# A change to a kernel

A Trainium2 kernel in Tile. Each change is traced through the code before it is run; then its result is given, and at the end why.

## The reference

~~~python
import numpy as np
import jax
import jax.numpy as jnp
def _softmax(x, axis=-1):
    return jax.nn.softmax(x, axis=axis)
def _gelu(x):
    return jax.nn.gelu(x, approximate=True)
def _silu(x):
    return jax.nn.silu(x)
def _sigmoid(x):
    return jax.nn.sigmoid(x)
def _layernorm(x, axis=-1, eps=1e-05):
    m = jnp.mean(x, axis=axis, keepdims=True)
    v = jnp.var(x, axis=axis, keepdims=True)
    return (x - m) / jnp.sqrt(v + eps)
def _scatter_add(tgt, idx, src, axis=0):
    return tgt.at[idx].add(src)
def _segment_sum(src, seg, n):
    return jax.ops.segment_sum(src, seg, n)
kernel_name = 'mk_recurrent_d1_jaxref_r4_831326'
def setup_inputs(seed: int=0):
    np.random.seed(seed)
    _w = jnp.asarray
    def _L0_attn_setup():
        import jax, jax.numpy as jnp
        import numpy as np
        from math import sqrt
        EMBED_DIM = 256
        NUM_HEADS = 16
        HEAD_DIM = EMBED_DIM // NUM_HEADS
        CAUSAL = True
        key = jax.random.key(seed)
        ks = jax.random.split(key, 5)
        B, S, E = (2, 512, EMBED_DIM)
        x = jax.random.normal(ks[0], (B, S, E), dtype=jnp.float32)
        scale = 1.0 / sqrt(E)
        Wq = jax.random.normal(ks[1], (E, E), dtype=jnp.float32) * scale
        Wk = jax.random.normal(ks[2], (E, E), dtype=jnp.float32) * scale
        Wv = jax.random.normal(ks[3], (E, E), dtype=jnp.float32) * scale
        Wo = jax.random.normal(ks[4], (E, E), dtype=jnp.float32) * scale
        return {'x': x, 'Wq': Wq, 'Wk': Wk, 'Wv': Wv, 'Wo': Wo}
    _L0_attn_in = _L0_attn_setup()
    def _L0_ffn_setup():
        import jax, jax.numpy as jnp
        import numpy as np
        DIM = 256
        HIDDEN = 768
        SCALE = 1.0 / 127.0
        def _dequant(w_int, dtype):
            return w_int.astype(dtype) * jnp.asarray(SCALE, dtype)
        key = jax.random.key(seed)
        k_x, k_g, k_u, k_d = jax.random.split(key, 4)
        x = jax.random.normal(k_x, (4, 512, DIM), dtype=jnp.float32)
        w_gate = jax.random.randint(k_g, (HIDDEN, DIM), -127, 128, dtype=jnp.int32)
        w_up = jax.random.randint(k_u, (HIDDEN, DIM), -127, 128, dtype=jnp.int32)
        w_down = jax.random.randint(k_d, (DIM, HIDDEN), -127, 128, dtype=jnp.int32)
        return {'x': x, 'w_gate': w_gate, 'w_up': w_up, 'w_down': w_down}
    _L0_ffn_in = _L0_ffn_setup()
    _d = {'L0_attn_x': _L0_attn_in['x'], 'L0_attn_Wq': _L0_attn_in['Wq'], 'L0_attn_Wk': _L0_attn_in['Wk'], 'L0_attn_Wv': _L0_attn_in['Wv'], 'L0_attn_Wo': _L0_attn_in['Wo'], 'L0_ffn_w_gate': _L0_ffn_in['w_gate'], 'L0_ffn_w_up': _L0_ffn_in['w_up'], 'L0_ffn_w_down': _L0_ffn_in['w_down']}
    _x0 = _d['L0_attn_x']
    _d['L0_attn_x'] = jax.random.normal(jax.random.fold_in(jax.random.key(seed), 1), (16, 512, 256), dtype=_x0.dtype)
    del _x0
    return _d
def reference(L0_attn_x, L0_attn_Wq, L0_attn_Wk, L0_attn_Wv, L0_attn_Wo, L0_ffn_w_gate, L0_ffn_w_up, L0_ffn_w_down):
    def _L0_attn_ref(x, Wq, Wk, Wv, Wo):
        import jax, jax.numpy as jnp
        import numpy as np
        from math import sqrt
        EMBED_DIM = 256
        NUM_HEADS = 16
        HEAD_DIM = EMBED_DIM // NUM_HEADS
        CAUSAL = True
        B, S, E = x.shape
        H, D = (NUM_HEADS, HEAD_DIM)
        def proj(W):
            y = jnp.einsum('bse,fe->bsf', x, W)
            return y.reshape(B, S, H, D).transpose(0, 2, 1, 3)
        q, k, v = (proj(Wq), proj(Wk), proj(Wv))
        scores = jnp.einsum('bhsd,bhtd->bhst', q, k)
        if CAUSAL:
            mask = jnp.triu(jnp.ones((S, S), dtype=bool), k=1)
            scores = jnp.where(mask, -jnp.inf, scores)
        attn = jax.nn.softmax(scores / sqrt(D), axis=-1)
        out = jnp.einsum('bhst,bhtd->bhsd', attn, v)
        out = out.transpose(0, 2, 1, 3).reshape(B, S, E)
        return jnp.einsum('bse,fe->bsf', out, Wo)
    def _L0_ffn_ref(x, w_gate, w_up, w_down):
        import jax, jax.numpy as jnp
        import numpy as np
        DIM = 256
        HIDDEN = 768
        SCALE = 1.0 / 127.0
        def _dequant(w_int, dtype):
            return w_int.astype(dtype) * jnp.asarray(SCALE, dtype)
        wg = _dequant(w_gate, x.dtype)
        wu = _dequant(w_up, x.dtype)
        wd = _dequant(w_down, x.dtype)
        gate = jnp.einsum('bsd,hd->bsh', x, wg)
        up = jnp.einsum('bsd,hd->bsh', x, wu)
        h = jax.nn.silu(gate) * up
        return jnp.einsum('bsh,dh->bsd', h, wd)
    x = L0_attn_x
    xn = _layernorm(x, axis=-1)
    s = _L0_attn_ref(xn, L0_attn_Wq, L0_attn_Wk, L0_attn_Wv, L0_attn_Wo)
    g = _silu(_L0_ffn_ref(xn, L0_ffn_w_gate, L0_ffn_w_up, L0_ffn_w_down))
    x = x + s * g
    return x
_drawn_inputs = setup_inputs
def setup_inputs(seed=0):
    import zlib
    import numpy as np
    out = dict(_drawn_inputs(seed))
    spreads = {}
    factors = {}
    for name, (base, spread) in spreads.items():
        noise = np.random.default_rng([zlib.crc32(name.encode()), seed]).standard_normal(out[name].shape)
        drawn = base * np.exp(spread * noise) if base else spread * noise
        out[name] = jnp.asarray(drawn.astype(out[name].dtype))
    for name, factor in factors.items():
        out[name] = (out[name] * factor).astype(out[name].dtype)
    return out
~~~

## The kernel

This version passes the check below.

~~~python
from contextlib import ExitStack
import concourse.bass as bass
import concourse.tile as tile
from concourse import mybir
from concourse.masks import make_identity
from concourse._compat import with_exitstack
F32 = mybir.dt.float32
F32R = mybir.dt.float32r
I32 = mybir.dt.int32
AF = mybir.ActivationFunctionType
ALU = mybir.AluOpType
PSUM = bass.MemoryType.PSUM
DRAM = bass.MemoryType.DRAM
NH, HD, E, S, HID = 16, 16, 256, 512, 768
NB, NC, NHC = S // 128, E // 128, HID // 128
EPS = 1e-5
NEG = -3.0e37
BIG = 3.0e38
QSC = 1.0 / 127.0
MBANKS = (
    ((0, 3, 0),), ((1, 3, 0),), ((0, 2, 0), (0, 0, 384)), ((1, 2, 0), (1, 0, 384)),
    ((0, 1, 0), (1, 1, 256)),
)
EBANKS = (
    ((0, 0, 0, 512, 0),), ((1, 0, 0, 512, 0),),
    ((0, 1, 128, 512, 0), (0, 3, 384, 512, 384)), ((1, 1, 128, 512, 0), (1, 3, 384, 512, 384)),
    ((0, 2, 256, 512, 0), (1, 2, 384, 512, 256), (1, 2, 256, 384, 384)),
)
@with_exitstack
def tile_layer(ctx: ExitStack, tc: tile.TileContext, x, wq, wk, wv, wo, wg, wu, wd, out):
    nc = tc.nc
    BATCH = x.shape[0]
    const = ctx.enter_context(tc.tile_pool(name="const", bufs=1))
    ident = const.tile([128, 128], F32, name="ident")
    make_identity(nc, ident)
    tri = const.tile([128, 512], F32, name="tri")
    nc.gpsimd.memset(tri, 0.0)
    nc.gpsimd.affine_select(
        out=tri[:, 384:512], in_=tri[:, 384:512], pattern=[[-1, 128]],
        compare_op=ALU.is_ge, fill=NEG, base=0, channel_multiplier=1,
    )
    mhalf = const.tile([128, NB], F32, name="mhalf")
    nc.gpsimd.memset(mhalf, -0.5)
    wsp = {}
    wint = {}
    for name in ("q", "k", "v", "o"):
        wsp[name] = (
            const.tile([128, NC, E], F32R, name=f"w{name}h"),
            const.tile([128, NC, E], F32R, name=f"w{name}l"),
        )
    for name, n, f in (("g", NC, HID), ("u", NC, HID), ("d", NHC, E)):
        wint[name] = const.tile([128, n, f], F32R, name=f"wi{name}")
    with tc.tile_pool(name="wload", bufs=2) as wl:
        for name, w in (("q", wq), ("k", wk), ("v", wv), ("o", wo)):
            raw = wl.tile([128, NC, E], F32, name="raw")
            nc.sync.dma_start(out=raw, in_=w.rearrange("(c p) f -> p c f", p=128))
            hi, lo = wsp[name]
            nc.scalar.copy(hi, raw)
            nc.vector.tensor_tensor(lo, raw, hi.bitcast(F32), ALU.subtract)
        for name, w in (("g", wg), ("u", wu), ("d", wd)):
            n = wint[name].shape[1]
            rawi = wl.tile([128, 1536], I32, name="rawi")
            rv = rawi.rearrange("p (c f) -> p c f", c=n)
            nc.sync.dma_start(out=rv, in_=w.rearrange("(c p) f -> p c f", p=128))
            nc.vector.tensor_copy(wint[name], rv)
    qst = [const.tile([128, 4, S], F32R, name=f"qst{i}") for i in range(2)]
    kst = [const.tile([128, 4, S], F32R, name=f"kst{i}") for i in range(2)]
    vst = [const.tile([128, NB, 8, 32], F32, name=f"vst{i}") for i in range(4)]
    for t in vst:
        nc.gpsimd.memset(t, 1.0)
    for t in kst:
        for a in range(2):
            nc.sync.dma_start(
                out=t[64 * a + 48 : 64 * a + 49].rearrange("p a s -> p (a s)").bitcast(F32),
                in_=vst[0][0:2].rearrange("p a b c -> p (a b c)"),
            )
    dr = ctx.enter_context(tc.tile_pool(name="dr", bufs=2, space=DRAM))
    xp = ctx.enter_context(tc.tile_pool(name="xp", bufs=3))
    xnp = ctx.enter_context(tc.tile_pool(name="xnp", bufs=1))
    xtp = ctx.enter_context(tc.tile_pool(name="xtp", bufs=2))
    evp = ctx.enter_context(tc.tile_pool(name="evp", bufs=5))
    sm = ctx.enter_context(tc.tile_pool(name="sm", bufs=2))
    pp = ctx.enter_context(tc.tile_pool(name="pp", bufs=3))
    nrm = ctx.enter_context(tc.tile_pool(name="nrm", bufs=1))
    ffp = ctx.enter_context(tc.tile_pool(name="ffp", bufs=2))
    hp_ = ctx.enter_context(tc.tile_pool(name="hp", bufs=1))
    yp = ctx.enter_context(tc.tile_pool(name="yp", bufs=1))
    ps_m = ctx.enter_context(tc.tile_pool(name="ps_m", bufs=2, space=PSUM))
    ps_e = ctx.enter_context(tc.tile_pool(name="ps_e", bufs=2, space=PSUM))
    ps_v = ctx.enter_context(tc.tile_pool(name="ps_v", bufs=1, space=PSUM))
    ps_g = ctx.enter_context(tc.tile_pool(name="ps_g", bufs=3, space=PSUM))
    junk = const.tile([128, S], F32, name="junk")
    def split3(ps, terms):
        n = len(terms)
        for i, (l, r) in enumerate(terms):
            nc.tensor.matmul(ps, l, r, start=(i == 0), stop=(i == n - 1))
    def stage_a(b):
        xt = xp.tile([128, NB, E], F32, name="xt")
        nc.sync.dma_start(out=xt, in_=x[b].rearrange("(i p) e -> p i e", p=128))
        st6 = sm.tile([128, NB, 6], F32, name="st6")
        mv = sm.tile([128, NB, 2], F32, name="mv")
        for i in range(NB):
            nc.vector.bn_stats(out=st6[:, i, :], in_=xt[:, i, :])
            nc.vector.bn_aggr(out=mv[:, i, :], in_=st6[:, i, :])
        ve = sm.tile([128, NB], F32, name="ve")
        nc.gpsimd.tensor_scalar(ve, mv[:, :, 1], EPS, None, ALU.add)
        rstd = sm.tile([128, NB], F32, name="rstd")
        nc.gpsimd.tensor_tensor(rstd, ve, mhalf, ALU.pow)
        xn = xnp.tile([128, NB, E], F32, name="xn")
        for i in range(NB):
            nc.vector.tensor_scalar(
                xn[:, i, :], xt[:, i, :], mv[:, i, 0:1], rstd[:, i : i + 1],
                ALU.subtract, ALU.mult,
            )
        xh = xtp.tile([128, NC, S], F32R, name="xh")
        xl = xtp.tile([128, NC, S], F32R, name="xl")
        for c in range(NC):
            ps = ps_g.tile([128, 512], F32, name="psg")
            for i in range(NB):
                nc.tensor.transpose(
                    ps[:, i * 128 : (i + 1) * 128], xn[:, i, c * 128 : (c + 1) * 128], ident
                )
            nc.scalar.copy(xh[:, c, :], ps)
            nc.vector.tensor_tensor(xl[:, c, :], ps, xh[:, c, :].bitcast(F32), ALU.subtract)
        scr = {}
        for name in ("q", "k"):
            wh, wl_ = wsp[name]
            sc = dr.tile([NH, 2, HD, S], F32, name=f"sc{name}")
            scr[name] = sc
            for c in range(NC):
                fs = slice(c * 128, (c + 1) * 128)
                ps = ps_g.tile([128, 512], F32, name="psg")
                terms = []
                for ec in range(NC):
                    terms += [
                        (wh[:, ec, fs], xh[:, ec, :]),
                        (wh[:, ec, fs], xl[:, ec, :]),
                        (wl_[:, ec, fs], xh[:, ec, :]),
                    ]
                split3(ps, terms)
                eh = evp.tile([128, S], F32R, name="ev")
                nc.scalar.copy(eh, ps)
                el = evp.tile([128, S], F32R, name="ev")
                nc.vector.tensor_tensor(el, ps, eh.bitcast(F32), ALU.subtract)
                nc.sync.dma_start(out=sc[8 * c : 8 * c + 8, 0], in_=eh.bitcast(F32))
                nc.sync.dma_start(out=sc[8 * c : 8 * c + 8, 1], in_=el.bitcast(F32))
        wh, wl_ = wsp["v"]
        vv = [vst[(2 * b + hf) % 4] for hf in range(2)]
        for ip in range(2):
            ps = ps_g.tile([128, 512], F32, name="psg")
            for k in range(2):
                ts_ = slice((2 * ip + k) * 128, (2 * ip + k + 1) * 128)
                terms = []
                for ec in range(NC):
                    terms += [
                        (xh[:, ec, ts_], wh[:, ec, :]),
                        (xh[:, ec, ts_], wl_[:, ec, :]),
                        (xl[:, ec, ts_], wh[:, ec, :]),
                    ]
                split3(ps[:, k * 256 : (k + 1) * 256], terms)
            pv4 = ps.rearrange("p (k h d) -> p k h d", k=2, d=HD)
            for hf in range(2):
                nc.scalar.copy(
                    vv[hf][:, 2 * ip : 2 * ip + 2, :, 0:HD], pv4[:, :, 8 * hf : 8 * hf + 8, :]
                )
        return xt, xh, xl, scr, vv
    def load_stack(scr, hf, slot):
        qs, ks = qst[slot], kst[slot]
        vq = scr["q"].rearrange("(f p a) r d s -> f a (r d) p s", f=2, a=2)
        vk = scr["k"].rearrange("(f p a) r d s -> f a (r d) p s", f=2, a=2)
        for a in range(2):
            o = 64 * a
            nc.sync.dma_start(out=qs[o : o + 32].bitcast(F32), in_=vq[hf, a])
            nc.sync.dma_start(out=qs[o + 32 : o + 48].bitcast(F32), in_=vq[hf, a, 0:16])
            nc.sync.dma_start(out=ks[o : o + 16].bitcast(F32), in_=vk[hf, a, 0:16])
            nc.sync.dma_start(out=ks[o + 16 : o + 48].bitcast(F32), in_=vk[hf, a])
        return qs, ks
    def stage_m(qs, ks):
        mt = sm.tile([128, 32], F32, name="mt")
        for g in range(2):
            p0 = 2 * g
            for grp in MBANKS:
                tiles = [ps_m.tile([128, 512], F32, name="psm") for a in range(2)]
                for h, i, off in grp:
                    n = 128 * (i + 1)
                    for a in range(2):
                        o = 64 * a
                        nc.tensor.matmul(
                            tiles[a][:, off : off + n],
                            qs[o : o + 48, p0 + h, i * 128 : (i + 1) * 128],
                            ks[o : o + 48, p0 + h, 0:n],
                            start=True, stop=True,
                        )
                for h, i, off in grp:
                    n = 128 * (i + 1)
                    for a in range(2):
                        col = a * 16 + (p0 + h) * 4 + i
                        nc.vector.tensor_tensor_reduce(
                            out=junk[:, 0:n], in0=tiles[a][:, off : off + n],
                            in1=tri[:, 512 - n : 512], scale=-1.0, scalar=BIG,
                            op0=ALU.add, op1=ALU.min, accum_out=mt[:, col : col + 1],
                        )
        pst = ps_g.tile([32, 128], F32, name="psg")
        nc.tensor.transpose(pst, mt, ident)
        mrow = sm.tile([32, 128], F32R, name="mrow")
        nc.scalar.copy(mrow, pst)
        for a in range(2):
            nc.sync.dma_start(
                out=qs[64 * a + 48 : 64 * a + 49]
                .rearrange("o p (i s) -> o (p i) s", s=128).bitcast(F32),
                in_=mrow[16 * a : 16 * a + 16, :].bitcast(F32),
            )
    def stage_e(qs, ks, vv, scp, hf):
        for g in range(2):
            p0 = 2 * g
            pt = [pp.tile([128, 5, 512], F32, name="pt") for a in range(2)]
            for bank, grp in enumerate(EBANKS):
                tiles = [ps_e.tile([128, 512], F32, name="pse") for a in range(2)]
                for h, j, s0, s1, off in grp:
                    for a in range(2):
                        o = 64 * a
                        nc.tensor.matmul(
                            tiles[a][:, off : off + s1 - s0],
                            ks[o : o + 49, p0 + h, j * 128 : (j + 1) * 128],
                            qs[o : o + 49, p0 + h, s0:s1],
                            start=True, stop=True,
                        )
                for a in range(2):
                    nc.scalar.activation(pt[a][:, bank, :], tiles[a], AF.Exp, scale=0.25)
            for a in range(2):
                for v, nb in ((pt[a][:, 0:5, 0:128], 5), (pt[a][:, 2:5, 384:512], 3)):
                    nc.gpsimd.affine_select(
                        out=v, in_=v, pattern=[[0, nb], [1, 128]],
                        compare_op=ALU.is_ge, fill=0.0, base=0, channel_multiplier=-1,
                    )
            pv = ps_v.tile([128, 512], F32, name="psv")
            for j in range(NB):
                for h in range(2):
                    for a in range(2):
                        c = 2 * h + a
                        for bank, grp in enumerate(EBANKS):
                            for hh, jj, s0, s1, off in grp:
                                if (hh, jj) == (h, j):
                                    nc.tensor.matmul(
                                        pv[32 * c : 32 * c + 32, s0:s1],
                                        vv[:, j, 4 * g + c, :],
                                        pt[a][:, bank, off : off + s1 - s0],
                                        start=(j == 0), stop=(j == NB - 1),
                                        tile_position=(0, 32 * c),
                                    )
            pvs = evp.tile([128, S], F32, name="pvs", bufs=2)
            nc.scalar.copy(pvs, pv)
            nc.sync.dma_start(out=scp[2 * hf + g].rearrange("c r s -> (c r) s"), in_=pvs)
    def stage_n(scp, xt, gt, b):
        oh = nrm.tile([128, NC, S], F32R, name="oh")
        ol = nrm.tile([128, NC, S], F32R, name="ol")
        for c in range(NC):
            num = nrm.tile([128, S], F32, name="num")
            den = nrm.tile([128, S], F32, name="den")
            v = scp[2 * c : 2 * c + 2].rearrange("g c r s -> (g c) r s")
            nc.sync.dma_start(out=num, in_=v[:, 0:16, :])
            nc.sync.dma_start(out=den, in_=v[:, 16:32, :])
            nc.vector.reciprocal(den, den)
            nc.vector.tensor_tensor(num, num, den, ALU.mult)
            nc.scalar.copy(oh[:, c, :], num)
            nc.gpsimd.tensor_tensor(ol[:, c, :], num, oh[:, c, :].bitcast(F32), ALU.subtract)
        wh, wl_ = wsp["o"]
        for ip in range(2):
            ps = ps_g.tile([128, 512], F32, name="psg")
            for k in range(2):
                ts_ = slice((2 * ip + k) * 128, (2 * ip + k + 1) * 128)
                terms = []
                for fc in range(NC):
                    terms += [
                        (oh[:, fc, ts_], wh[:, fc, :]),
                        (oh[:, fc, ts_], wl_[:, fc, :]),
                        (ol[:, fc, ts_], wh[:, fc, :]),
                    ]
                split3(ps[:, k * 256 : (k + 1) * 256], terms)
            go = gt[ip]
            gof = go.rearrange("p k e -> p (k e)")
            nc.vector.scalar_tensor_tensor(
                gof, gof, 0.25 * QSC * QSC * QSC, ps, ALU.mult, ALU.mult
            )
            nc.gpsimd.tensor_tensor(go, go, xt[:, 2 * ip : 2 * ip + 2, :], ALU.add)
            nc.sync.dma_start(
                out=out[b, 256 * ip : 256 * ip + 256].rearrange("(k p) e -> p k e", p=128),
                in_=go,
            )
    def stage_f(xh, xl):
        gt = []
        for t in range(2):
            ts2 = slice(256 * t, 256 * t + 256)
            hh = hp_.tile([128, NHC, 256], F32R, name="hh")
            hl = hp_.tile([128, NHC, 256], F32R, name="hl")
            for hc2 in range(NHC // 2):
                pgu = []
                for w in (wint["g"], wint["u"]):
                    ps = ps_g.tile([128, 2, 256], F32, name="psg")
                    pgu.append(ps)
                    for k in range(2):
                        hs = slice((2 * hc2 + k) * 128, (2 * hc2 + k + 1) * 128)
                        split3(ps[:, k, :], [
                            (w[:, ec, hs], xx[:, ec, ts2])
                            for ec in range(NC) for xx in (xh, xl)
                        ])
                th = ffp.tile([128, 2, 256], F32, name="th")
                nc.scalar.activation(th, pgu[0], AF.Tanh, scale=0.5 * QSC)
                h2 = ffp.tile([128, 2, 256], F32, name="h2")
                nc.vector.scalar_tensor_tensor(h2, th, 1.0, pgu[0], ALU.add, ALU.mult)
                nc.vector.tensor_tensor(h2, h2, pgu[1], ALU.mult)
                hv = slice(2 * hc2, 2 * hc2 + 2)
                nc.scalar.copy(hh[:, hv, :], h2)
                nc.gpsimd.tensor_tensor(hl[:, hv, :], h2, hh[:, hv, :].bitcast(F32), ALU.subtract)
            psy = ps_g.tile([128, 2, 256], F32, name="psg")
            for k in range(2):
                split3(psy[:, k, :], [
                    (ht[:, hc, k * 128 : (k + 1) * 128], wint["d"][:, hc, :])
                    for hc in range(NHC) for ht in (hh, hl)
                ])
            th = ffp.tile([128, 2, 256], F32, name="th")
            nc.scalar.activation(th, psy, AF.Tanh, scale=0.25 * QSC * QSC * QSC)
            go = yp.tile([128, 2, 256], F32, name="go", bufs=3)
            nc.vector.scalar_tensor_tensor(go, th, 1.0, psy, ALU.add, ALU.mult)
            gt.append(go)
        return gt
    nxt = stage_a(0)
    for b in range(BATCH):
        xt, xh, xl, scr, vv = nxt
        stacks = []
        for hf in range(2):
            st = load_stack(scr, hf, hf)
            stage_m(*st)
            stacks.append(st)
        if b + 1 < BATCH:
            nxt = stage_a(b + 1)
        scp = dr.tile([4, 4, 32, S], F32, name="scp")
        for hf in range(2):
            stage_e(*stacks[hf], vv[hf], scp, hf)
        gt = stage_f(xh, xl)
        stage_n(scp, xt, gt, b)
_NAMES = [
    "L0_attn_x", "L0_attn_Wq", "L0_attn_Wk", "L0_attn_Wv", "L0_attn_Wo",
    "L0_ffn_w_gate", "L0_ffn_w_up", "L0_ffn_w_down",
]
def kernel(**inputs):
    import numpy as np
    import concourse.bacc as bacc
    from concourse.bass_utils import run_bass_kernel_spmd
    nc = bacc.Bacc("TRN2", target_bir_lowering=False, num_devices=1)
    arrays, args = {}, []
    for name in _NAMES:
        a = np.asarray(inputs[name])
        if a.ndim == 2:
            a = a.T
        a = np.ascontiguousarray(a)
        arrays[f"in_{name}"] = a
        args.append(
            nc.dram_tensor(f"in_{name}", a.shape, mybir.dt.from_np(a.dtype), kind="ExternalInput").ap()
        )
    o = nc.dram_tensor("out_0", inputs["L0_attn_x"].shape, F32, kind="ExternalOutput").ap()
    with tile.TileContext(nc) as tc:
        tile_layer(tc, *args, o)
    r = run_bass_kernel_spmd(nc, [arrays], core_ids=[0])
    return r.results[0]["out_0"]
~~~

## The check

Each version is built for the chip and then run in the instruction-level simulator with its race detector on. The run must end, and the outputs must be finite and agree with the reference within bounds. A version can fail by a data race, a semaphore race, a deadlock, NaN or inf, wrong values, a read of memory that it has not written, or a refusal by the build. The simulator fills memory that was never written with NaN and refuses most reads of bytes that still belong to an earlier tile. Tile gives a tile its slot at its first write; tiles of one tag take their slots in the order in which the code first writes them, while other ready work may be reordered; a deadlock over slots is found when the kernel is built.

## Change 1, to the kernel above

~~~diff
--- before.py
+++ after.py
@@ -16,6 +16,7 @@
 EPS = 1e-5
 NEG = -3.0e37
 BIG = 3.0e38
+PSB = (2, 2, 1, 3)
 QSC = 1.0 / 127.0
 MBANKS = (
     ((0, 3, 0),), ((1, 3, 0),), ((0, 2, 0), (0, 0, 384)), ((1, 2, 0), (1, 0, 384)),
@@ -63,8 +64,8 @@
             rv = rawi.rearrange("p (c f) -> p c f", c=n)
             nc.sync.dma_start(out=rv, in_=w.rearrange("(c p) f -> p c f", p=128))
             nc.vector.tensor_copy(wint[name], rv)
-    qst = [const.tile([128, 4, S], F32R, name=f"qst{i}") for i in range(2)]
-    kst = [const.tile([128, 4, S], F32R, name=f"kst{i}") for i in range(2)]
+    qst = [const.tile([128, 2, S], F32R, name=f"qst{i}") for i in range(4)]
+    kst = [const.tile([128, 2, S], F32R, name=f"kst{i}") for i in range(4)]
     vst = [const.tile([128, NB, 8, 32], F32, name=f"vst{i}") for i in range(4)]
     for t in vst:
         nc.gpsimd.memset(t, 1.0)
@@ -72,31 +73,32 @@
         for a in range(2):
             nc.sync.dma_start(
                 out=t[64 * a + 48 : 64 * a + 49].rearrange("p a s -> p (a s)").bitcast(F32),
-                in_=vst[0][0:2].rearrange("p a b c -> p (a b c)"),
+                in_=vst[0][0:1].rearrange("p a b c -> p (a b c)"),
             )
     dr = ctx.enter_context(tc.tile_pool(name="dr", bufs=2, space=DRAM))
-    xp = ctx.enter_context(tc.tile_pool(name="xp", bufs=3))
-    xnp = ctx.enter_context(tc.tile_pool(name="xnp", bufs=1))
+    xp = ctx.enter_context(tc.tile_pool(name="xp", bufs=2))
     xtp = ctx.enter_context(tc.tile_pool(name="xtp", bufs=2))
-    evp = ctx.enter_context(tc.tile_pool(name="evp", bufs=5))
+    evp = ctx.enter_context(tc.tile_pool(name="evp", bufs=4))
     sm = ctx.enter_context(tc.tile_pool(name="sm", bufs=2))
-    pp = ctx.enter_context(tc.tile_pool(name="pp", bufs=3))
+    pp = ctx.enter_context(tc.tile_pool(name="pp", bufs=4))
     nrm = ctx.enter_context(tc.tile_pool(name="nrm", bufs=1))
     ffp = ctx.enter_context(tc.tile_pool(name="ffp", bufs=2))
     hp_ = ctx.enter_context(tc.tile_pool(name="hp", bufs=1))
-    yp = ctx.enter_context(tc.tile_pool(name="yp", bufs=1))
-    ps_m = ctx.enter_context(tc.tile_pool(name="ps_m", bufs=2, space=PSUM))
-    ps_e = ctx.enter_context(tc.tile_pool(name="ps_e", bufs=2, space=PSUM))
-    ps_v = ctx.enter_context(tc.tile_pool(name="ps_v", bufs=1, space=PSUM))
-    ps_g = ctx.enter_context(tc.tile_pool(name="ps_g", bufs=3, space=PSUM))
-    junk = const.tile([128, S], F32, name="junk")
-    def split3(ps, terms):
+    yp = ctx.enter_context(tc.tile_pool(name="yp", bufs=4))
+    ps_m = ctx.enter_context(tc.tile_pool(name="ps_m", bufs=PSB[0], space=PSUM))
+    ps_e = ctx.enter_context(tc.tile_pool(name="ps_e", bufs=PSB[1], space=PSUM))
+    ps_v = ctx.enter_context(tc.tile_pool(name="ps_v", bufs=PSB[2], space=PSUM))
+    ps_g = ctx.enter_context(tc.tile_pool(name="ps_g", bufs=PSB[3], space=PSUM))
+    T = {}
+    def accum(ps, terms):
         n = len(terms)
         for i, (l, r) in enumerate(terms):
             nc.tensor.matmul(ps, l, r, start=(i == 0), stop=(i == n - 1))
-    def stage_a(b):
-        xt = xp.tile([128, NB, E], F32, name="xt")
+    def load_x(b):
+        T["x", b] = xt = xp.tile([128, NB, E], F32, name="xt")
         nc.sync.dma_start(out=xt, in_=x[b].rearrange("(i p) e -> p i e", p=128))
+    def norm_x(b):
+        xt = T.pop(("x", b))
         st6 = sm.tile([128, NB, 6], F32, name="st6")
         mv = sm.tile([128, NB, 2], F32, name="mv")
         for i in range(NB):
@@ -106,239 +108,309 @@
         nc.gpsimd.tensor_scalar(ve, mv[:, :, 1], EPS, None, ALU.add)
         rstd = sm.tile([128, NB], F32, name="rstd")
         nc.gpsimd.tensor_tensor(rstd, ve, mhalf, ALU.pow)
-        xn = xnp.tile([128, NB, E], F32, name="xn")
+        T["xn", b] = xn = xt
         for i in range(NB):
             nc.vector.tensor_scalar(
                 xn[:, i, :], xt[:, i, :], mv[:, i, 0:1], rstd[:, i : i + 1],
                 ALU.subtract, ALU.mult,
             )
-        xh = xtp.tile([128, NC, S], F32R, name="xh")
-        xl = xtp.tile([128, NC, S], F32R, name="xl")
-        for c in range(NC):
-            ps = ps_g.tile([128, 512], F32, name="psg")
-            for i in range(NB):
-                nc.tensor.transpose(
-                    ps[:, i * 128 : (i + 1) * 128], xn[:, i, c * 128 : (c + 1) * 128], ident
+        T["xT", b] = (
+            xtp.tile([128, NC, S], F32R, name="xh"),
+            xtp.tile([128, NC, S], F32R, name="xl"),
+        )
+    def transpose_x(b, c):
+        xn = T["xn", b]
+        xh, xl = T["xT", b]
+        ps = ps_g.tile([128, 512], F32, name="psg")
+        for i in range(NB):
+            nc.tensor.transpose(
+                ps[:, i * 128 : (i + 1) * 128], xn[:, i, c * 128 : (c + 1) * 128], ident
+            )
+        nc.scalar.copy(xh[:, c, :], ps)
+        nc.vector.tensor_tensor(xl[:, c, :], ps, xh[:, c, :].bitcast(F32), ALU.subtract)
+    def project_qk(b, name, c):
+        xh, xl = T["xT", b]
+        wh, wl_ = wsp[name]
+        if c == 0:
+            T[name, b] = dr.tile([NH, 2, HD, S], F32, name=f"sc{name}")
+        sc = T[name, b]
+        fs = slice(c * 128, (c + 1) * 128)
+        ps = ps_g.tile([128, 512], F32, name="psg")
+        terms = []
+        for ec in range(NC):
+            terms += [
+                (wh[:, ec, fs], xh[:, ec, :]),
+                (wh[:, ec, fs], xl[:, ec, :]),
+                (wl_[:, ec, fs], xh[:, ec, :]),
+            ]
+        accum(ps, terms)
+        eh = evp.tile([128, S], F32R, name="ev")
+        nc.scalar.copy(eh, ps)
+        el = evp.tile([128, S], F32R, name="ev")
+        nc.vector.tensor_tensor(el, ps, eh.bitcast(F32), ALU.subtract)
+        nc.sync.dma_start(out=sc[8 * c : 8 * c + 8, 0], in_=eh.bitcast(F32))
+        nc.sync.dma_start(out=sc[8 * c : 8 * c + 8, 1], in_=el.bitcast(F32))
+    def project_v(b, ip):
+        xh, xl = T["xT", b]
+        wh, wl_ = wsp["v"]
+        ps = ps_g.tile([128, 512], F32, name="psg")
+        for k in range(2):
+            ts_ = slice((2 * ip + k) * 128, (2 * ip + k + 1) * 128)
+            terms = []
+            for ec in range(NC):
+                terms += [
+                    (xh[:, ec, ts_], wh[:, ec, :]),
+                    (xh[:, ec, ts_], wl_[:, ec, :]),
+                    (xl[:, ec, ts_], wh[:, ec, :]),
+                ]
+            accum(ps[:, k * 256 : (k + 1) * 256], terms)
+        pv4 = ps.rearrange("p (k h d) -> p k h d", k=2, d=HD)
+        for hf in range(2):
+            nc.scalar.copy(
+                vst[(2 * b + hf) % 4][:, 2 * ip : 2 * ip + 2, :, 0:HD],
+                pv4[:, :, 8 * hf : 8 * hf + 8, :],
+            )
+    def load_stack(n):
+        b, g = divmod(n, 4)
+        qs, ks = qst[n % 4], kst[n % 4]
+        vq = T["q", b].rearrange("(g p a) r d s -> g a (r d) p s", g=4, a=2)
+        vk = T["k", b].rearrange("(g p a) r d s -> g a (r d) p s", g=4, a=2)
+        for a in range(2):
+            o = 64 * a
+            nc.sync.dma_start(out=qs[o : o + 32].bitcast(F32), in_=vq[g, a])
+            nc.sync.dma_start(out=ks[o + 16 : o + 48].bitcast(F32), in_=vk[g, a])
+            nc.sync.dma_start(out=qs[o + 32 : o + 48].bitcast(F32), in_=vq[g, a, 0:16])
+            nc.sync.dma_start(out=ks[o : o + 16].bitcast(F32), in_=vk[g, a, 0:16])
+    def row_max(n, bank):
+        qs, ks = qst[n % 4], kst[n % 4]
+        if bank == 0:
+            T["mt", n] = sm.tile([128, 16], F32, name="mt")
+        mt = T["mt", n]
+        grp = MBANKS[bank]
+        tiles = [ps_m.tile([128, 512], F32, name="psm") for a in range(2)]
+        for h, i, off in grp:
+            w = 128 * (i + 1)
+            for a in range(2):
+                o = 64 * a
+                nc.tensor.matmul(
+                    tiles[a][:, off : off + w],
+                    qs[o : o + 48, h, i * 128 : (i + 1) * 128],
+                    ks[o : o + 48, h, 0:w],
+                    start=True, stop=True,
                 )
-            nc.scalar.copy(xh[:, c, :], ps)
-            nc.vector.tensor_tensor(xl[:, c, :], ps, xh[:, c, :].bitcast(F32), ALU.subtract)
-        scr = {}
-        for name in ("q", "k"):
-            wh, wl_ = wsp[name]
-            sc = dr.tile([NH, 2, HD, S], F32, name=f"sc{name}")
-            scr[name] = sc
-            for c in range(NC):
-                fs = slice(c * 128, (c + 1) * 128)
-                ps = ps_g.tile([128, 512], F32, name="psg")
-                terms = []
-                for ec in range(NC):
-                    terms += [
-                        (wh[:, ec, fs], xh[:, ec, :]),
-                        (wh[:, ec, fs], xl[:, ec, :]),
-                        (wl_[:, ec, fs], xh[:, ec, :]),
-                    ]
-                split3(ps, terms)
-                eh = evp.tile([128, S], F32R, name="ev")
-                nc.scalar.copy(eh, ps)
-                el = evp.tile([128, S], F32R, name="ev")
-                nc.vector.tensor_tensor(el, ps, eh.bitcast(F32), ALU.subtract)
-                nc.sync.dma_start(out=sc[8 * c : 8 * c + 8, 0], in_=eh.bitcast(F32))
-                nc.sync.dma_start(out=sc[8 * c : 8 * c + 8, 1], in_=el.bitcast(F32))
-        wh, wl_ = wsp["v"]
-        vv = [vst[(2 * b + hf) % 4] for hf in range(2)]
-        for ip in range(2):
-            ps = ps_g.tile([128, 512], F32, name="psg")
-            for k in range(2):
-                ts_ = slice((2 * ip + k) * 128, (2 * ip + k + 1) * 128)
-                terms = []
-                for ec in range(NC):
-                    terms += [
-                        (xh[:, ec, ts_], wh[:, ec, :]),
-                        (xh[:, ec, ts_], wl_[:, ec, :]),
-                        (xl[:, ec, ts_], wh[:, ec, :]),
-                    ]
-                split3(ps[:, k * 256 : (k + 1) * 256], terms)
-            pv4 = ps.rearrange("p (k h d) -> p k h d", k=2, d=HD)
-            for hf in range(2):
-                nc.scalar.copy(
-                    vv[hf][:, 2 * ip : 2 * ip + 2, :, 0:HD], pv4[:, :, 8 * hf : 8 * hf + 8, :]
+        for a in range(2):
+            for h, i, off in grp:
+                w = 128 * (i + 1)
+                col = a * 8 + h * 4 + i
+                nc.vector.tensor_tensor_reduce(
+                    out=tiles[a][:, off : off + w], in0=tiles[a][:, off : off + w],
+                    in1=tri[:, 512 - w : 512], scale=-1.0, scalar=BIG,
+                    op0=ALU.add, op1=ALU.min, accum_out=mt[:, col : col + 1],
                 )
-        return xt, xh, xl, scr, vv
-    def load_stack(scr, hf, slot):
-        qs, ks = qst[slot], kst[slot]
-        vq = scr["q"].rearrange("(f p a) r d s -> f a (r d) p s", f=2, a=2)
-        vk = scr["k"].rearrange("(f p a) r d s -> f a (r d) p s", f=2, a=2)
-        for a in range(2):
-            o = 64 * a
-            nc.sync.dma_start(out=qs[o : o + 32].bitcast(F32), in_=vq[hf, a])
-            nc.sync.dma_start(out=qs[o + 32 : o + 48].bitcast(F32), in_=vq[hf, a, 0:16])
-            nc.sync.dma_start(out=ks[o : o + 16].bitcast(F32), in_=vk[hf, a, 0:16])
-            nc.sync.dma_start(out=ks[o + 16 : o + 48].bitcast(F32), in_=vk[hf, a])
-        return qs, ks
-    def stage_m(qs, ks):
-        mt = sm.tile([128, 32], F32, name="mt")
-        for g in range(2):
-            p0 = 2 * g
-            for grp in MBANKS:
-                tiles = [ps_m.tile([128, 512], F32, name="psm") for a in range(2)]
-                for h, i, off in grp:
-                    n = 128 * (i + 1)
-                    for a in range(2):
-                        o = 64 * a
-                        nc.tensor.matmul(
-                            tiles[a][:, off : off + n],
-                            qs[o : o + 48, p0 + h, i * 128 : (i + 1) * 128],
-                            ks[o : o + 48, p0 + h, 0:n],
-                            start=True, stop=True,
-                        )
-                for h, i, off in grp:
-                    n = 128 * (i + 1)
-                    for a in range(2):
-                        col = a * 16 + (p0 + h) * 4 + i
-                        nc.vector.tensor_tensor_reduce(
-                            out=junk[:, 0:n], in0=tiles[a][:, off : off + n],
-                            in1=tri[:, 512 - n : 512], scale=-1.0, scalar=BIG,
-                            op0=ALU.add, op1=ALU.min, accum_out=mt[:, col : col + 1],
-                        )
-        pst = ps_g.tile([32, 128], F32, name="psg")
-        nc.tensor.transpose(pst, mt, ident)
-        mrow = sm.tile([32, 128], F32R, name="mrow")
+    def put_max(n):
+        qs = qst[n % 4]
+        pst = ps_g.tile([16, 128], F32, name="psg")
+        nc.tensor.transpose(pst, T.pop(("mt", n)), ident)
+        mrow = sm.tile([16, 128], F32R, name="mrow")
         nc.scalar.copy(mrow, pst)
         for a in range(2):
             nc.sync.dma_start(
                 out=qs[64 * a + 48 : 64 * a + 49]
                 .rearrange("o p (i s) -> o (p i) s", s=128).bitcast(F32),
-                in_=mrow[16 * a : 16 * a + 16, :].bitcast(F32),
-            )
-    def stage_e(qs, ks, vv, scp, hf):
-        for g in range(2):
-            p0 = 2 * g
-            pt = [pp.tile([128, 5, 512], F32, name="pt") for a in range(2)]
-            for bank, grp in enumerate(EBANKS):
-                tiles = [ps_e.tile([128, 512], F32, name="pse") for a in range(2)]
-                for h, j, s0, s1, off in grp:
-                    for a in range(2):
-                        o = 64 * a
-                        nc.tensor.matmul(
-                            tiles[a][:, off : off + s1 - s0],
-                            ks[o : o + 49, p0 + h, j * 128 : (j + 1) * 128],
-                            qs[o : o + 49, p0 + h, s0:s1],
-                            start=True, stop=True,
-                        )
-                for a in range(2):
-                    nc.scalar.activation(pt[a][:, bank, :], tiles[a], AF.Exp, scale=0.25)
+                in_=mrow[8 * a : 8 * a + 8, :].bitcast(F32),
+            )
+    def weigh(n, bank):
+        qs, ks = qst[n % 4], kst[n % 4]
+        if bank == 0:
+            T["p", n] = [pp.tile([128, 5, 512], F32, name="pt") for a in range(2)]
+        pt = T["p", n]
+        tiles = [ps_e.tile([128, 512], F32, name="pse") for a in range(2)]
+        for h, j, s0, s1, off in EBANKS[bank]:
             for a in range(2):
-                for v, nb in ((pt[a][:, 0:5, 0:128], 5), (pt[a][:, 2:5, 384:512], 3)):
-                    nc.gpsimd.affine_select(
-                        out=v, in_=v, pattern=[[0, nb], [1, 128]],
-                        compare_op=ALU.is_ge, fill=0.0, base=0, channel_multiplier=-1,
-                    )
-            pv = ps_v.tile([128, 512], F32, name="psv")
-            for j in range(NB):
-                for h in range(2):
-                    for a in range(2):
-                        c = 2 * h + a
-                        for bank, grp in enumerate(EBANKS):
-                            for hh, jj, s0, s1, off in grp:
-                                if (hh, jj) == (h, j):
-                                    nc.tensor.matmul(
-                                        pv[32 * c : 32 * c + 32, s0:s1],
-                                        vv[:, j, 4 * g + c, :],
-                                        pt[a][:, bank, off : off + s1 - s0],
-                                        start=(j == 0), stop=(j == NB - 1),
-                                        tile_position=(0, 32 * c),
-                                    )
+                o = 64 * a
+                nc.tensor.matmul(
+                    tiles[a][:, off : off + s1 - s0],
+                    ks[o : o + 49, h, j * 128 : (j + 1) * 128],
+                    qs[o : o + 49, h, s0:s1],
+                    start=True, stop=True,
+                )
+        for a in range(2):
+            nc.scalar.activation(pt[a][:, bank, :], tiles[a], AF.Exp, scale=0.25)
+    def mask(n):
+        pt = T["p", n]
+        for a in range(2):
+            for v, nb in ((pt[a][:, 0:5, 0:128], 5), (pt[a][:, 2:5, 384:512], 3)):
+                nc.gpsimd.affine_select(
+                    out=v, in_=v, pattern=[[0, nb], [1, 128]],
+                    compare_op=ALU.is_ge, fill=0.0, base=0, channel_multiplier=-1,
+                )
+    def attend(n, j):
+        b, g = divmod(n, 4)
+        vv = vst[(n // 2) % 4]
+        pt = T["p", n]
+        if j == 0:
+            T["pv", n] = ps_v.tile([128, 512], F32, name="psv")
+        pv = T["pv", n]
+        for h in range(2):
+            for a in range(2):
+                c = 2 * h + a
+                for bank, grp in enumerate(EBANKS):
+                    for hh, jj, s0, s1, off in grp:
+                        if (hh, jj) == (h, j):
+                            nc.tensor.matmul(
+                                pv[32 * c : 32 * c + 32, s0:s1],
+                                vv[:, j, 4 * (g % 2) + c, :],
+                                pt[a][:, bank, off : off + s1 - s0],
+                                start=(j == 0), stop=(j == NB - 1),
+                                tile_position=(0, 32 * c),
+                            )
+        if j == NB - 1:
+            if g == 0:
+                T["scp", b] = dr.tile([4, 4, 32, S], F32, name="scp")
             pvs = evp.tile([128, S], F32, name="pvs", bufs=2)
             nc.scalar.copy(pvs, pv)
-            nc.sync.dma_start(out=scp[2 * hf + g].rearrange("c r s -> (c r) s"), in_=pvs)
-    def stage_n(scp, xt, gt, b):
-        oh = nrm.tile([128, NC, S], F32R, name="oh")
-        ol = nrm.tile([128, NC, S], F32R, name="ol")
-        for c in range(NC):
-            num = nrm.tile([128, S], F32, name="num")
-            den = nrm.tile([128, S], F32, name="den")
-            v = scp[2 * c : 2 * c + 2].rearrange("g c r s -> (g c) r s")
-            nc.sync.dma_start(out=num, in_=v[:, 0:16, :])
-            nc.sync.dma_start(out=den, in_=v[:, 16:32, :])
-            nc.vector.reciprocal(den, den)
-            nc.vector.tensor_tensor(num, num, den, ALU.mult)
-            nc.scalar.copy(oh[:, c, :], num)
-            nc.gpsimd.tensor_tensor(ol[:, c, :], num, oh[:, c, :].bitcast(F32), ALU.subtract)
+            nc.sync.dma_start(out=T["scp", b][g].rearrange("c r s -> (c r) s"), in_=pvs)
+            del T["p", n], T["pv", n]
+    def denominators(b, c):
+        v = T["scp", b][2 * c : 2 * c + 2].rearrange("g c r s -> (g c) r s")
+        den = nrm.tile([64, 64], F32, name="den")
+        nc.sync.dma_start(out=den, in_=v[:, 16, :].rearrange("h (u s) -> h u s", s=64))
+        rec = nrm.tile([64, 64], F32, name="rec")
+        nc.vector.reciprocal(rec, den)
+        if c == 0:
+            T["scr", b] = dr.tile([NH, S], F32, name="scr")
+        nc.sync.dma_start(
+            out=T["scr", b][8 * c : 8 * c + 8].rearrange("h (u s) -> h u s", s=64), in_=rec
+        )
+    def normalise(b, c):
+        v = T["scp", b][2 * c : 2 * c + 2].rearrange("g c r s -> (g c) r s")
+        if c == 0:
+            T["o", b] = (
+                nrm.tile([128, NC, S], F32R, name="oh"), nrm.tile([128, NC, S], F32R, name="ol")
+            )
+        oh, ol = T["o", b]
+        num = nrm.tile([128, S], F32, name="num")
+        rden = nrm.tile([128, S], F32, name="rden")
+        nc.sync.dma_start(out=num, in_=v[:, 0:16, :])
+        nc.sync.dma_start(
+            out=rden,
+            in_=T["scr", b][8 * c : 8 * c + 8].unsqueeze(1).broadcast_to((8, 16, S)),
+        )
+        nc.vector.tensor_tensor(num, num, rden, ALU.mult)
+        nc.scalar.copy(oh[:, c, :], num)
+        nc.gpsimd.tensor_tensor(ol[:, c, :], num, oh[:, c, :].bitcast(F32), ALU.subtract)
+    def project_o(b, ip):
+        oh, ol = T["o", b]
         wh, wl_ = wsp["o"]
-        for ip in range(2):
-            ps = ps_g.tile([128, 512], F32, name="psg")
+        xr = yp.tile([128, 2, E], F32, name="xr", bufs=2)
+        rows = slice(256 * ip, 256 * ip + 256)
+        nc.sync.dma_start(out=xr, in_=x[b, rows].rearrange("(k p) e -> p k e", p=128))
+        ps = ps_g.tile([128, 512], F32, name="psg")
+        for k in range(2):
+            ts_ = slice((2 * ip + k) * 128, (2 * ip + k + 1) * 128)
+            terms = []
+            for fc in range(NC):
+                terms += [
+                    (oh[:, fc, ts_], wh[:, fc, :]),
+                    (oh[:, fc, ts_], wl_[:, fc, :]),
+                    (ol[:, fc, ts_], wh[:, fc, :]),
+                ]
+            accum(ps[:, k * 256 : (k + 1) * 256], terms)
+        go = T.pop(("g", b, ip))
+        gof = go.rearrange("p k e -> p (k e)")
+        nc.vector.scalar_tensor_tensor(gof, gof, 0.25 * QSC * QSC * QSC, ps, ALU.mult, ALU.mult)
+        nc.gpsimd.tensor_tensor(go, go, xr, ALU.add)
+        nc.sync.dma_start(out=out[b, rows].rearrange("(k p) e -> p k e", p=128), in_=go)
+    def gate_up(b, t, hc2):
+        xh, xl = T["xT", b]
+        ts2 = slice(256 * t, 256 * t + 256)
+        if hc2 == 0:
+            T["h", b, t] = (
+                hp_.tile([128, NHC, 256], F32R, name="hh"),
+                hp_.tile([128, NHC, 256], F32R, name="hl"),
+            )
+        hh, hl = T["h", b, t]
+        pgu = []
+        for w in (wint["g"], wint["u"]):
+            ps = ps_g.tile([128, 2, 256], F32, name="psg")
+            pgu.append(ps)
             for k in range(2):
-                ts_ = slice((2 * ip + k) * 128, (2 * ip + k + 1) * 128)
-                terms = []
-                for fc in range(NC):
-                    terms += [
-                        (oh[:, fc, ts_], wh[:, fc, :]),
-                        (oh[:, fc, ts_], wl_[:, fc, :]),
-                        (ol[:, fc, ts_], wh[:, fc, :]),
-                    ]
-                split3(ps[:, k * 256 : (k + 1) * 256], terms)
-            go = gt[ip]
-            gof = go.rearrange("p k e -> p (k e)")
-            nc.vector.scalar_tensor_tensor(
-                gof, gof, 0.25 * QSC * QSC * QSC, ps, ALU.mult, ALU.mult
-            )
-            nc.gpsimd.tensor_tensor(go, go, xt[:, 2 * ip : 2 * ip + 2, :], ALU.add)
-            nc.sync.dma_start(
-                out=out[b, 256 * ip : 256 * ip + 256].rearrange("(k p) e -> p k e", p=128),
-                in_=go,
-            )
-    def stage_f(xh, xl):
-        gt = []
-        for t in range(2):
-            ts2 = slice(256 * t, 256 * t + 256)
-            hh = hp_.tile([128, NHC, 256], F32R, name="hh")
-            hl = hp_.tile([128, NHC, 256], F32R, name="hl")
-            for hc2 in range(NHC // 2):
-                pgu = []
-                for w in (wint["g"], wint["u"]):
-                    ps = ps_g.tile([128, 2, 256], F32, name="psg")
-                    pgu.append(ps)
-                    for k in range(2):
-                        hs = slice((2 * hc2 + k) * 128, (2 * hc2 + k + 1) * 128)
-                        split3(ps[:, k, :], [
-                            (w[:, ec, hs], xx[:, ec, ts2])
-                            for ec in range(NC) for xx in (xh, xl)
-                        ])
-                th = ffp.tile([128, 2, 256], F32, name="th")
-                nc.scalar.activation(th, pgu[0], AF.Tanh, scale=0.5 * QSC)
-                h2 = ffp.tile([128, 2, 256], F32, name="h2")
-                nc.vector.scalar_tensor_tensor(h2, th, 1.0, pgu[0], ALU.add, ALU.mult)
-                nc.vector.tensor_tensor(h2, h2, pgu[1], ALU.mult)
-                hv = slice(2 * hc2, 2 * hc2 + 2)
-                nc.scalar.copy(hh[:, hv, :], h2)
-                nc.gpsimd.tensor_tensor(hl[:, hv, :], h2, hh[:, hv, :].bitcast(F32), ALU.subtract)
-            psy = ps_g.tile([128, 2, 256], F32, name="psg")
-            for k in range(2):
-                split3(psy[:, k, :], [
-                    (ht[:, hc, k * 128 : (k + 1) * 128], wint["d"][:, hc, :])
-                    for hc in range(NHC) for ht in (hh, hl)
+                hs = slice((2 * hc2 + k) * 128, (2 * hc2 + k + 1) * 128)
+                accum(ps[:, k, :], [
+                    (w[:, ec, hs], xx[:, ec, ts2]) for ec in range(NC) for xx in (xh, xl)
                 ])
-            th = ffp.tile([128, 2, 256], F32, name="th")
-            nc.scalar.activation(th, psy, AF.Tanh, scale=0.25 * QSC * QSC * QSC)
-            go = yp.tile([128, 2, 256], F32, name="go", bufs=3)
-            nc.vector.scalar_tensor_tensor(go, th, 1.0, psy, ALU.add, ALU.mult)
-            gt.append(go)
-        return gt
-    nxt = stage_a(0)
-    for b in range(BATCH):
-        xt, xh, xl, scr, vv = nxt
-        stacks = []
-        for hf in range(2):
-            st = load_stack(scr, hf, hf)
-            stage_m(*st)
-            stacks.append(st)
-        if b + 1 < BATCH:
-            nxt = stage_a(b + 1)
-        scp = dr.tile([4, 4, 32, S], F32, name="scp")
-        for hf in range(2):
-            stage_e(*stacks[hf], vv[hf], scp, hf)
-        gt = stage_f(xh, xl)
-        stage_n(scp, xt, gt, b)
+        th = ffp.tile([128, 2, 256], F32, name="th")
+        nc.scalar.activation(th, pgu[0], AF.Tanh, scale=0.5 * QSC)
+        h2 = ffp.tile([128, 2, 256], F32, name="h2")
+        nc.vector.scalar_tensor_tensor(h2, th, 1.0, pgu[0], ALU.add, ALU.mult)
+        nc.vector.tensor_tensor(h2, h2, pgu[1], ALU.mult)
+        hv = slice(2 * hc2, 2 * hc2 + 2)
+        nc.scalar.copy(hh[:, hv, :], h2)
+        nc.gpsimd.tensor_tensor(hl[:, hv, :], h2, hh[:, hv, :].bitcast(F32), ALU.subtract)
+    def down(b, t):
+        hh, hl = T.pop(("h", b, t))
+        psy = ps_g.tile([128, 2, 256], F32, name="psg")
+        for k in range(2):
+            accum(psy[:, k, :], [
+                (ht[:, hc, k * 128 : (k + 1) * 128], wint["d"][:, hc, :])
+                for hc in range(NHC) for ht in (hh, hl)
+            ])
+        th = ffp.tile([128, 2, 256], F32, name="th")
+        nc.scalar.activation(th, psy, AF.Tanh, scale=0.25 * QSC * QSC * QSC)
+        T["g", b, t] = go = yp.tile([128, 2, 256], F32, name="go")
+        nc.vector.scalar_tensor_tensor(go, th, 1.0, psy, ALU.add, ALU.mult)
+    def plan(n):
+        streams = []
+        def stream(*steps):
+            streams.append([f for f in steps if f is not None])
+        def on(shift):
+            b, g = divmod(n - shift, 4)
+            return b, g, 0 <= b < BATCH
+        ngrp = 4 * BATCH
+        if 0 <= n < ngrp:
+            stream(*[lambda k=k: weigh(n, k) for k in range(5)], lambda: mask(n))
+        if 0 <= n - 1 < ngrp:
+            stream(*[lambda j=j: attend(n - 1, j) for j in range(NB)])
+        if 0 <= n + 2 < ngrp:
+            stream(*[lambda k=k: row_max(n + 2, k) for k in range(5)], lambda: put_max(n + 2))
+        if 0 <= n + 3 < ngrp:
+            stream(lambda: load_stack(n + 3))
+        b, g, ok = on(-6)
+        if ok and g == 0:
+            stream(lambda: load_x(b))
+        b1, g, ok = on(-5)
+        if ok:
+            stream(*{
+                0: [lambda: norm_x(b1), lambda: transpose_x(b1, 0), lambda: transpose_x(b1, 1)],
+                1: [lambda: project_qk(b1, "q", 0), lambda: project_qk(b1, "k", 0)],
+                2: [lambda: project_qk(b1, "q", 1), lambda: project_qk(b1, "k", 1)],
+                3: [lambda: project_v(b1, 0), lambda: project_v(b1, 1)],
+            }[g])
+        b2, g2, ok = on(-2)
+        if ok:
+            t = g2 // 2
+            stream(*(
+                [lambda: gate_up(b2, t, 0), lambda: gate_up(b2, t, 1)] if g2 % 2 == 0
+                else [lambda: gate_up(b2, t, 2), lambda: down(b2, t)]
+            ))
+        b3, g3, ok = on(3)
+        if ok:
+            stream(*{
+                0: [lambda: denominators(b3, 0)],
+                1: [lambda: normalise(b3, 0)],
+                2: [lambda: denominators(b3, 1)],
+                3: [lambda: normalise(b3, 1)],
+            }[g3])
+        b4, g4, ok = on(7)
+        if ok and g4 == 0:
+            stream(lambda: project_o(b4, 0), lambda: project_o(b4, 1))
+        return streams
+    for n in range(-6, 4 * BATCH + 9):
+        steps = []
+        for si, st in enumerate(plan(n)):
+            steps += [((k + 0.5) / len(st), si, f) for k, f in enumerate(st)]
+        for _, _, f in sorted(steps, key=lambda v: v[:2]):
+            f()
 _NAMES = [
     "L0_attn_x", "L0_attn_Wq", "L0_attn_Wk", "L0_attn_Wv", "L0_attn_Wo",
     "L0_ffn_w_gate", "L0_ffn_w_up", "L0_ffn_w_down",
~~~

### Trace

1. Hunks in order.
- `PSB = (2, 2, 1, 3)`: the PSUM pools keep 2+2+1+3 = 8 banks.
- `qst`, `kst`: four tiles of [128, 2, S] replace two of [128, 4, S], same bytes. The ones row now comes from `vst[0][0:1]`.
- Pools: `xp` 2, `xnp` and `junk` gone, `evp` 4, `pp` 4, `yp` 4.
- `norm_x` normalises in place; `project_o` reloads x into `xr`.
- `load_stack`, `row_max`, `put_max`, `weigh`, `mask`, `attend` work per group n = 4b+g; `tensor_tensor_reduce` writes back into its PSUM input.
- New `denominators` (`den`, `rec`, DRAM `scr`); `normalise` loads `rden` by a broadcast DMA.
- `plan` and the sorted step loop replace the batch loop.

2. Schedule, from `on(shift)`. For batch b: `load_x` at n=4b-6, `norm_x` and transposes 4b-5, q0/k0 at 4b-4, q1/k1 at 4b-3, `project_v` 4b-2. FFN runs 4b-2 to 4b+1. Denominators and normalise run 4b+3 to 4b+6; `project_o` at 4b+7. Group m: load at m-3, max at m-2, weigh at m, attend at m+1. The last `project_o` (b=15) is n=67, inside `range(-6, 73)`. The lambdas use b, b1..b4, t, each bound once per `plan` call.

3. Does `load_stack` read scratch before it is written? Group 4b loads at n=4b-3 and reads heads 0-3, written with c=0 at 4b-4. Group 4b+1 (heads 4-7) is also c=0. Group 4b+2 loads at 4b-1 and needs c=1, written at 4b-3. `T["q", b]` is made at c==0. Head index is 4g+2p+a in `(g p a)`, and `attend` uses c = 2h+a with V head `4*(g % 2)+c` of half (n//2)%4 = (2b+g//2)%4, the index `project_v` writes. These match.

4. Stack slot reuse. At step n, `weigh` reads slot n%4, `row_max`/`put_max` use (n+2)%4, `load_stack` writes (n+3)%4 = (n-1)%4, last read by `weigh(n-1)` in step n-1. Three distinct slots. Ones row: out is 1×(2·512) = 1024 elements, in is 4·8·32 = 1024. `put_max`: col = a·8+h·4+i gives 16 columns; rows 8a..8a+8 × 128 fill `(p i) s` = 8×128.

5. `vst` reuse. `project_v(b)` at 4b-2 writes tiles (2b, 2b+1)%4, last read by batch b-2, whose last attend is group 4b-5 at step 4b-4. Batch b-1 attends on the other two tiles. Columns 16:32 stay 1.0 since only `0:HD` is written.

6. Is `scp` read early? `denominators(b,0)` at 4b+3 needs groups 4b and 4b+1, attended at 4b+1 and 4b+2. `denominators(b,1)` at 4b+5 needs 4b+3, attended at 4b+4. `scp` of b is last read at 4b+6; b+1 is first written at 4b+5, b+2 at 4b+9. Row 16 is the first ones column of V, so it is the denominator. `den` [64,64] gets h·8+u on partitions, and `rec` returns by the same pattern. `rden` partition h·16+d gets row h, the layout of `num`. The Trainium skill, "DMA: Bandwidth & Descriptors", allows a repeating source; its warning on a leading small dim costs engines only (8 here). `scr` rows are written one step before their read.

7. Slot deadlocks. `xh`/`xl` (2 slots): b is written at 4b-5 and last read by `gate_up(b,1,2)` at 4b+1. b+2 is first written at 4b+3, after it. `hh`/`hl` (1 slot): `down(b,0)` at 4b-1 precedes `gate_up(b,1,0)` at 4b; `down(b,1)` at 4b+1 precedes b+1 at 4b+2. `go` (4 slots): written at 4b-1, 4b+1, 4b+3, 4b+5, 4b+7. The fifth, (b+2,0), at step 4b+7 needs the slot of (b,0). In that step `down` has key 0.75 and `project_o(b,0)` key 0.25, so the release comes first in the code, and it needs only `oh`/`ol` from 4b+6. `oh`/`ol` (1 slot): b+1 first written at 4b+8, after `project_o(b)`. `pt`: groups n and n-1 live, 4 tiles. `mt`: one per step. `psv`: one group, evacuated at j=3 in the same step. `psg`: each step function frees its own tiles, at most two together. `xt` b is last read at 4b-5.

8. PSUM in place. `out=tiles[a]` and `in0` are the same range, fp32, step 1; `in1=tri` is SBUF. The Trainium skill, "PSUM — Partial Sum Buffer", permits 4-byte VectorE writes and one PSUM tensor input. All matmuls of the bank are traced before the reductions and are single `start=True` groups, so no accumulation lands on the VectorE data. The next tile in the bank waits on release. The two row tiles keep separate PSUM tiles. Only `accum_out` is consumed.

9. `pv` accumulation is now interleaved with other matmuls, whose `start=True` falls in other banks. Each quadrant c has one j=0 piece over 0:512 (banks 0 and 1 of `EBANKS`), so every later piece adds onto set bits. `attend(n-1)` follows `mask(n-1)`, key 0.92 of the previous step.

10. In-place norm. `bn_stats` reads `xt` before `tensor_scalar` overwrites it, with `mv` and `rstd` as the dependency. The residual reads raw x from DRAM into `xr` with the same rows and rearrangement as the store.

11. SBUF per partition, KiB, old → new.
- const: ident 0.5, tri 2, mhalf padded, `wsp` 16, `wint` 18, `qst`+`kst` 32, `vst` 16: 84.5; `junk` 2 removed.
- `xp` 12 → 8; `xnp` 4 → 0; `xtp` 16.
- `evp` 10+4 → 8+4; `pp` 30 → 40.
- `nrm` 12 → oh 4, ol 4, num 2, rden 2, den and rec 0.5 = 12.5.
- `ffp` 8; `hp` 12; `yp` 6 → go 8 + xr 4 = 12; `sm` about 1.5.
Old total about 202. New: 84.5+8+16+12+40+12.5+8+12+12 = 205 plus `sm`.

12. Within 5 KiB, so in bytes. const: 512+2048+16384+18432+32768+16384 = 86528, plus `mhalf` 16 padded to at most 128 = 86656. Pools: 8192+16384+12288+40960+12800+8192+12288+12288 = 123392. `sm`, 2 slots each: `mrow` 1024; st6 96, mv 32, ve 16, rstd 16, mt 64, at most 128 each gives 1280; 2304. Total at most 212352. The Trainium skill, "SBUF — State Buffer", gives about 208 KiB usable. Margin is at least about 480 bytes, and about 1300 with 32-byte padding. `wload` (2·2+2·6 = 16 KiB) closes before the later pools open. Any further reservation by the builder or `make_identity` is not printed.

13. Weighing. Every read has an earlier write in code order, indices agree, and every slot is released before it is needed again. The nearest fault is SBUF space, which fits by about 480 to 1300 bytes of an approximate limit; a refusal there would come first. Next is the in-place PSUM `tensor_tensor_reduce`, closed by its fp32 output and single PSUM input. The riskiest new access is `go` (b+2,0) taking the slot of (b,0), closed by the sort placing `project_o(b4, 0)` ahead of `down`. The forecast is a pass.

Verdict before the run: it passes the check (chance of passing: 66 in 100).

### Result

The version passed the check.

## Why change 1 passed

A near version produced NaN or inf:

~~~text
NonfiniteError: scp_930 has 2048 nan elements, 50%
~~~

From that version to this one:

~~~diff
--- before.py
+++ after.py
@@ -394,5 +394,5 @@
                 else [lambda: gate_up(b2, t, 2), lambda: down(b2, t)]
             ))
-        b3, g3, ok = on(2)
+        b3, g3, ok = on(3)
         if ok:
             stream(*{
@@ -402,9 +402,9 @@
                 3: [lambda: normalise(b3, 1)],
             }[g3])
-        b4, g4, ok = on(6)
-        if ok and g4 < 2:
-            stream(lambda: project_o(b4, g4))
+        b4, g4, ok = on(7)
+        if ok and g4 == 0:
+            stream(lambda: project_o(b4, 0), lambda: project_o(b4, 1))
         return streams
-    for n in range(-6, 4 * BATCH + 8):
+    for n in range(-6, 4 * BATCH + 9):
         steps = []
         for si, st in enumerate(plan(n)):
~~~

The place where the near version failed is the read of `scp` in `denominators`. Tile orders accesses by the order in which the code traces them, so a read traced before its write gets no wait. The rule here comes from the code: `plan` and the sort on `(k + 0.5) / len(st)`.

Group m is stored into `T["scp", b][g]` only in `attend(n - 1, 3)`, at step m+1 with key 3.5/4 = 0.875. `denominators` is a one-step stream with key 0.5, so within one step it is traced first.

With `b3, g3, ok = on(3)`, `denominators(b, 0)` runs at step 4b+3 and reads groups 4b and 4b+1, stored at 4b+1 and 4b+2. `denominators(b, 1)` runs at 4b+5 and reads groups 4b+2 and 4b+3, stored at 4b+3 and 4b+4. Each read lies in the step after its last write.

With `on(2)` in the near version, `denominators(b, 0)` runs at 4b+2, ahead of the store of group 4b+1 in that same step. The read `v[:, 16, :]` covers 8 heads × 512 = 4096 elements. Four heads are unwritten, 4 × 512 = 2048, which is the message's "2048 nan elements, 50%" on `scp_930`. The message names no batch; likely it is b=0, c=0. On a chip the read would likely take stale DRAM bytes (not run).

The trace in hindsight. Step 6 decided it: it placed `denominators(b,0)` at 4b+3 after stores at 4b+1 and 4b+2, and `denominators(b,1)` at 4b+5 after 4b+4. Step 13 named the `go` slot as the riskiest access; the near version shows the `scp` read had only one step of margin. Step 12 rested on a guessed padding and an unprinted builder reservation, and said so; its total of 212352 bytes recounts. The result settles that the SBUF pools fit, that the build accepts the in-place PSUM `tensor_tensor_reduce` and the broadcast DMA into `rden`, and that no slot deadlock exists. It settles nothing about the chip.

To carry over. When a Tile kernel is recast as a software pipeline with step shifts and a sort key inside each step, list for every scratch read the step and key of its last producing write, and check that the write is traced first. A write late in a step serves only readers traced after it, which here means the next step.
